# A change to a kernel

A Trainium2 kernel in raw Bass. Each change is traced through the code before it is run; then its result is given, and at the end why.

## The inputs

The reference program's inputs, by name, type and shape:

~~~text
L0_attn_x: float32 [8, 256, 128]
L0_attn_gamma: float32 [128]
L0_attn_beta: float32 [128]
L0_attn_w_qkv: float32 [384, 128]
L0_ffn_wq: float32 [128, 128]
L0_ffn_wk: float32 [32, 128]
L0_ffn_wv: float32 [32, 128]
L0_ffn_wo: float32 [128, 128]
L0_ffn_q_gain: float32 [16]
L0_ffn_k_gain: float32 [4]
L0_ffn_fc_s1: float32 [8, 128, 64]
L0_ffn_fc_s2: float32 [8, 512, 64]
L0_ffn_fc_mix: float32 [8, 512, 128]
L0_ffn_fc_logits: float32 [8]
L0_ffn_pj_s1: float32 [8, 512, 64]
L0_ffn_pj_s2: float32 [8, 128, 64]
L0_ffn_pj_mix: float32 [8, 128, 512]
L0_ffn_pj_logits: float32 [8]
~~~

## The kernel

This version passes the check below. Parts that the changes do not touch are left out, as marked.

~~~python
from contextlib import ExitStack
import concourse.bass as bass
from concourse import mybir
F32 = mybir.dt.float32
BF16 = mybir.dt.bfloat16
U32 = mybir.dt.uint32
ALU = mybir.AluOpType
ACT = mybir.ActivationFunctionType
AX_X = mybir.AxisListType.X
P = 128
BATCH, SEQ, E = 8, 256, 128
HEADS, KV_HEADS, D = 16, 4, 8
GROUPS, QUADS = 4, 4
STRIP = 32
STRIPS = SEQ // STRIP
STREAMS = 4
TURNS = BATCH // STREAMS
TILES = SEQ // P
NHT = TILES * (HEADS + KV_HEADS)
ROWS = 3 * STRIP
MROWS = ROWS + QUADS
HID, BLK, BANK, TOPK = 512, 64, 8, 2
NB_IN = {"fc": E // BLK, "pj": HID // BLK}
SCALE = float(D) ** -0.5
LN_EPS, RMS_EPS = 1e-5, 1e-6
CONSTS = {}
# ... lines 27 to 31 left out
CONST_COLS = _at
def score_units():
    units = []
    for s in (7, 6, 5, 4):
        units += [[(s, 0, 2, 0)], [(s, 2, 2, 0)]]
    units += [[(3, 0, 4, 0)], [(2, 0, 4, 0)], [(1, 0, 4, 0), (0, 0, 4, 256)]]
    return units
def prob_units():
    units = []
    for a, b in ((0, None), (1, 7), (2, 6), (3, 5)):
        for g in (0, 2):
            unit = [(a, g, 2, 0)]
            if b is not None:
                unit.append((b, g, 2, 2 * (SEQ - STRIP * a)))
            units.append(unit)
    units.append([(4, 0, 4, 0)])
    return units
S_UNITS, P_UNITS = score_units(), prob_units()
NS, NP = len(S_UNITS), len(P_UNITS)
S_RING, T_RING, P_RING = 3, 2, 4
BLOCK_TICKS = 14
CORES = 2 * STREAMS
T_START = 3
UNIT_AT = {0: 0, 1: 1, 2: 2, 4: 3, 5: 4, 7: 5, 8: 6, 10: 7, 11: 8}
PRODUCT_AT = {3: 0, 6: 1, 9: 2, 12: 3, 13: 4}
T_TICKS = 14
S_USES = NS + 1
_SPLIT = [(0, "act", "high"), (1, "dve", "resid"), (1, "sp", "rows_high"), (2, "act", "mid"), (3, "sp", "rows_mid"),
          (3, "dve", "low"), (4, "sp", "rows_low"), (7, "dve", "bd_q"), (8, "dve", "bd_k0"),
          (9, "act", "bd_k1_0"), (10, "act", "bd_k1_1"), (11, "act", "bd_k1_2"), (12, "act", "bd_k1_3")]
CHAINS = {
    "load": [(0, "sp", "load")],
    "front": [(0, "dve", "ln_stats"), (0, "pool", "ln_root"), (1, "dve", "ln_out"), (2, "pe", "tr"),
              (3, "dve", "xt"), (3, "pe", "proj"), (6, "pe", "proj_v"), (7, "act", "vbd")]
             + [(4 + t, e, s) for t, e, s in _SPLIT],
    "middle": [(0, "pe", "perm"), (1, "dve", "residual"), (1, "dve", "ln_stats"), (1, "pool", "ln_root"), (2, "dve", "ln_out"),
               (2, "act", "squares"), (3, "dve", "rms_var"), (3, "pool", "rms_root"), (4, "dve", "rms_hat"), (5, "pe", "tr"),
               (6, "act", "xt"), (6, "pe", "proj_tok"), (7, "act", "tok_copy"), (7, "pe", "proj_v"), (8, "act", "vbd"),
# ... lines 70 to 72 left out
    "end": [(0, "pe", "wo"), (1, "dve", "residual"), (1, "act", "squares"), (1, "pool", "sum2"), (2, "dve", "rms_var"),
            (2, "pool", "rms_root"), (3, "dve", "rms_hat"), (4, "pe", "tr"), (5, "act", "xt"), (5, "pe", "fc0"),
            (6, "act", "relu0"), (6, "pe", "fc1"), (7, "dve", "square0"), (7, "act", "relu1"), (8, "dve", "square1"),
            (8, "pe", "pj"), (9, "dve", "last_sum"), (9, "dve", "ln_stats"), (9, "pool", "ln_root"), (10, "dve", "ln_out"),
            (11, "sp", "store")],
    "fold": [(0, "pe", "s1_tr"), (1, "dve", "s1_copy")]
            + [(m + t, e, f"{s}{m}") for m in range(2 * TOPK) for t, e, s in ((1, "pe", "mix"), (2, "act", "copy_a"), (2, "dve", "copy_b"), (3, "sp", "roll"))]
            + [(7, "pe", "fold_fc"), (8, "sp", "negatives"), (9, "pe", "fold_pj"), (10, "dve", "fold_copy"), (10, "pe", "fold_end")],
}
BD_K1 = ("bd_k1_0", "bd_k1_1", "bd_k1_2", "bd_k1_3")
FRONT_STEPS = ("perm", "tr", "proj", "proj_v", "proj_tok", "tr_qk", "wo", "fc0", "fc1", "pj")
class Schedule:
    def __init__(self, chains, maxima, products):
        self.maxima, self.products = maxima, products
        steps = [(start + t, n, i, engine, step, (kind, q)) for n, (start, kind, q) in enumerate(chains)
                 for i, (t, engine, step) in enumerate(CHAINS[kind])]
        self.steps = sorted(steps, key=lambda s: s[:3])
        self.ticks = max([self.steps[-1][0] + 1] + [start + NS + 2 for start, _ in maxima])
        self.count, self.use, taken, used = {}, {}, {}, [0, 0]
        for _, _, _, _, step, key in self.steps:
            taken[step] = taken.get(step, 0) + 1
            self.count[step, key] = taken[step]
            if step in FRONT_STEPS:
                bank = sum(used) % 2
                used[bank] += 1
                self.use[step, key] = (bank, used[bank])
    def maxima_at(self, tick):
        return [(i, core, tick - start) for i, (start, core) in enumerate(self.maxima) if 0 <= tick - start <= NS + 1]
    def products_at(self, tick):
        return [(i, core, UNIT_AT.get(tick - start), PRODUCT_AT.get(tick - start))
                for i, (start, core) in enumerate(self.products) if 0 <= tick - start < T_TICKS]
    def at(self, tick, engine):
        return [(step, key) for t, _, _, e, step, key in self.steps if t == tick and e == engine]
PROLOGUE = Schedule([(0, "front", 0), (9, "front", 1), (8, "fold", 0)], [(18, CORES)], [])
LOOP = Schedule([(0, "front", 2), (BLOCK_TICKS - 2, "front", 3)]
                + [((q + 1) * BLOCK_TICKS + T_START + 1, "middle", q) for q in range(STREAMS)]
                + [((q + 5) * BLOCK_TICKS + T_START, "end", q) for q in range(STREAMS)]
                + [((q + 5) * BLOCK_TICKS + 5, "load", q) for q in range(STREAMS)]
                + [(5 * BLOCK_TICKS + 13, "front", 0), (6 * BLOCK_TICKS + 13, "front", 1)],
                [(n * BLOCK_TICKS, n + 1) for n in range(CORES)],
                [(n * BLOCK_TICKS + (T_START if n else 0), n) for n in range(CORES)])
def keys_of(s):
    return STRIP * (s + 1)
def queries_of(s):
    return SEQ - STRIP * s
def build(nc, io, out):
    with ExitStack() as ctx:
        def sb(name, shape, dt=F32):
            return ctx.enter_context(nc.sbuf_tensor(name, shape, dt))
        def psum(name, shape, dt=F32):
            return ctx.enter_context(nc.psum_tensor(name, shape, dt))
        def sem(name):
            return ctx.enter_context(nc.semaphore(name))
        front = psum("front", [P, 2, 512])
        score = psum("score", [P, S_RING, 512])
        score_t = psum("score_t", [P, T_RING, 512])
        pv_bank = psum("pv_bank", [P, 512])
        cst = sb("cst", [P, CONST_COLS])
        def const(name):
            return cst[:, CONSTS[name][0]:CONSTS[name][1]]
        setup_ctx = ExitStack()
        def ts(name, shape, dt=F32):
            return setup_ctx.enter_context(nc.sbuf_tensor(name, shape, dt))
# ... lines 136 to 149 left out
        minus_half = sb("minus_half", [P, NHT])
        k_bd = [[sb(f"k_bd{q}_{n}", [MROWS, GROUPS * STRIPS, P], BF16) for n in range(2)] for q in range(STREAMS)]
        v_bd = [sb(f"v_bd{q}", [P, STRIPS, GROUPS, STRIP]) for q in range(STREAMS)]
        def per_stream(name, shape, dt=F32):
            return [sb(f"{name}{q}", shape, dt) for q in first_streams]
        def streams():
            return {
                "x_hat": per_stream("x_hat", [P, TILES, E]),
                "x1": per_stream("x1_", [P, TILES, E]), "y1": per_stream("y1_", [P, TILES, E]), "x2": per_stream("x2_", [P, TILES, E]),
                "x_t": per_stream("x_t", [P, SEQ]), "y_t": per_stream("y_t", [P, SEQ]),
                "q_rows": per_stream("q_rows", [MROWS, 2, GROUPS, SEQ], BF16),
                "k_rows": per_stream("k_rows", [ROWS, GROUPS, SEQ], BF16),
                "q_bd": per_stream("q_bd", [ROWS, GROUPS * STRIPS, P], BF16),
                "bn": per_stream("bn", [P, TILES, 6]), "mv": per_stream("mv", [P, TILES, 2]),
                "var_ln": per_stream("var_ln", [P, TILES]), "rstd_ln": per_stream("rstd_ln", [P, TILES]),
                "sumsq": per_stream("sumsq", [P, TILES]), "var_rms": per_stream("var_rms", [P, TILES]),
                "rstd_rms": per_stream("rstd_rms", [P, TILES])}
        x_in = [sb(f"x_in{q}", [P, TILES, E]) for q in range(STREAMS)]
        first_streams = (0, 1)
        S = streams()
        parts = sb("parts", [P, 3, 2 * SEQ], BF16)
        qk_res = sb("qk_res", [P, 2 * SEQ])
# ... lines 172 to 196 left out
        first_streams = (2, 3)
        for name, tiles in streams().items():
            S[name] += tiles
        x_hat, x1, y1, x2, x_t, y_t = (S[n] for n in ("x_hat", "x1", "y1", "x2", "x_t", "y_t"))
        q_rows, k_rows, q_bd = (S[n] for n in ("q_rows", "k_rows", "q_bd"))
        bn, mv, var_ln, rstd_ln, sumsq, var_rms, rstd_rms = (S[n] for n in ("bn", "mv", "var_ln", "rstd_ln", "sumsq", "var_rms", "rstd_rms"))
        junk = sb("junk", [P, E])
        qk_tok, qk_sq, qk_n = (sb(n, [P, NHT * D]) for n in ("qk_tok", "qk_sq", "qk_n"))
        qk_c, qk_s = qk_tok, qk_sq
        head_ss, head_var, head_rt, head_rr, head_rg = (sb(n, [P, NHT]) for n in ("head_ss", "head_var", "head_rt", "head_rr", "head_rg"))
        rot = sb("rot", [P, 2 * SEQ])
        relu = sb("relu", [P, 2 * SEQ])
        hid_t = sb("hid_t", [P, 4, SEQ])
        probs = sb("probs", [P, P_RING, 512])
        rden = sb("rden", [P, SEQ])
        cst_in, wqkv_in, w_in, affine_in, gain_done, logit_in, bank_in = (sem(n) for n in (
            "cst_in", "wqkv_in", "w_in", "affine_in", "gain_in_done", "logit_in", "bank_in"))
        top_done, exp_done, coef_done, coefp_done, coefb_done = (sem(n) for n in ("top_done", "exp_done", "coef_done", "coefp_done", "coefb_done"))
# ... lines 215 to 217 left out
        pool_set, set_chain = sem("pool_set"), sem("set_chain")
        turn_sems = []
        def tsem(name):
            s = sem(name)
            turn_sems.append(s)
            return s
        done = {n: tsem(n + "_done") for n in (
            "ln_stats", "ln_root", "ln_out", "squares", "rms_var", "rms_root", "rms_hat", "high", "mid", "low",
            "vbd", "bd_q", "bd_k0", "bd_k1_3", "head_sums", "head_root", "head_norm", "rope_cos", "rope_sin", "rope_add",
            "sum2", "square0", "square1")}
        loaded = [tsem(f"loaded{q}") for q in range(STREAMS)]
        front_full = [tsem("front0_full"), tsem("front1_full")]
        front_read = [tsem("front0_read"), tsem("front1_read")]
        rows_q0, rows_k0, rows_p1, stored = (tsem(n) for n in ("rows_q0", "rows_k0", "rows_p1", "stored"))
        s_done, s_read, m_ready, m_in = (tsem(n) for n in ("s_done", "s_read", "m_ready", "m_in"))
        t_done, p_ready, pv_done, y_ready = (tsem(n) for n in ("t_done", "p_ready", "pv_done", "y_ready"))
        dve_order = tsem("dve_order")
        def flat(tile):
            return tile[:].rearrange("p t e -> p (t e)")
        def source(key):
            return "proj" if key[0] == "front" else "tr_qk"
        members = []
        def sync_setup(sp):
            sp.dma_start(logits[:, 0, :], io["fc_logits"].rearrange("(a b) -> a b", a=1)).then_inc(logit_in, 16)
            sp.dma_start(logits[:, 1, :], io["pj_logits"].rearrange("(a b) -> a b", a=1)).then_inc(logit_in, 16)
            sp.dma_start(cst[:], io["consts"]).then_inc(cst_in, 16)
            sp.dma_start(x_in[0][:], io["x"][0].rearrange("(t p) e -> p t e", p=P)).then_inc(loaded[0], 16)
            sp.dma_start(w_raw[:, 0:3, :], io["w_qkv"].rearrange("(s p) e -> p s e", p=P)).then_inc(wqkv_in, 16)
            sp.dma_start(gamma[:], io["gamma"].rearrange("(a b) -> a b", b=1)).then_inc(affine_in, 16)
            sp.dma_start(beta[:], io["beta"].rearrange("(a b) -> a b", b=1)).then_inc(affine_in, 16)
            sp.dma_start(w_raw[:, 3, :], io["wq"]).then_inc(w_in, 16)
            sp.dma_start(w_raw[:, 4, :], io["wo"]).then_inc(w_in, 16)
            sp.dma_start(wkv_raw[0:32, :], io["wk"]).then_inc(w_in, 16)
            sp.dma_start(wkv_raw[32:64, :], io["wv"]).then_inc(w_in, 16)
# ... lines 252 to 269 left out
            for q in range(1, STREAMS):
                sp.dma_start(x_in[q][:], io["x"][q].rearrange("(t p) e -> p t e", p=P)).then_inc(loaded[q], 16)
            sp.dma_start(gain_in[:, 0:HEADS], io["q_gain"].partition_broadcast(P)).then_inc(gain_done, 16)
            sp.dma_start(gain_in[:, HEADS:], io["k_gain"].partition_broadcast(P)).then_inc(gain_done, 16)
        def sync_negatives(sp):
            sp.wait_ge(b16_ready, 1)
            for q in range(STREAMS):
                for n in range(2):
                    src = negsel[ROWS:MROWS, :].rearrange("p (o n) -> p o n", o=1).to_broadcast([QUADS, GROUPS * STRIPS, P])
                    sp.dma_start(k_bd[q][n][ROWS:MROWS, :, :], src).then_inc(neg_in, 16)
        def pool_setup(pool):
            nc.gpsimd.memset(minus_half[:], -0.5).then_inc(pool_set, 1)
            for q in range(STREAMS):
                nc.gpsimd.memset(v_bd[q][:], 0.0).then_inc(pool_set, 1)
            pool.wait_ge(pool_set, 1 + STREAMS)
        def scalar_setup(act):
            act.wait_ge(coef_done, 1)
            nc.scalar.activation(coef_tmp[:, 1, :], coef_tmp[:, 0, :], ACT.Exp).then_inc(exp_done, 1)
            act.wait_ge(pool_set, 1 + STREAMS)
        def vector_setup(dve):
            n_chain = [0]
            def link(ins):
                n_chain[0] += 1
                ins.then_inc(set_chain, 1)
                dve.wait_ge(set_chain, n_chain[0])
            dve.wait_ge(logit_in, 32)
            for w in range(2):
                nc.vector.max(top_v[:, w, :], logits[:, w, :]).then_inc(set_chain, 1)
                n_chain[0] += 1
            dve.wait_ge(set_chain, n_chain[0])
# ... lines 300 to 304 left out
            link(nc.vector.reciprocal(coef[:, :, 0], coef_tmp[:, 2, :]))
            nc.vector.tensor_tensor(coef[:, :, 1], coef[:, :, 0], coef_tmp[:, 1, :], ALU.mult).then_inc(coef_done, 1)
            dve.wait_ge(cst_in, 16)
            nc.vector.tensor_copy(ident_b[:], const("ident"))
# ... lines 309 to 321 left out
        def vector_fold(dve, step):
            if step == "s1_copy":
                dve.wait_ge(w_tr, 1)
                nc.vector.tensor_copy(wqk_t[:, 0:P], score[:, 0, 0:128])
                nc.vector.tensor_copy(wqk_t[:, P:P + 32], score[:, 0, 128:160])
                for g in range(GROUPS):
                    nc.vector.tensor_copy(wv_t[1][:].rearrange("p (j g c) -> p j g c", j=4, g=4)[:, :, g, :],
                                          score[:, 0, 160:192].rearrange("p (j c) -> p j c", j=4))
                nc.vector.tensor_copy(wo_t[:], score[:, 0, 256:384]).then_inc(w_ready, 1)
                dve.wait_ge(coefp_done, 1)
                nc.vector.tensor_copy(coef_b[:], score[0:BLK, 2, 0:4]).then_inc(coefb_done, 1)
                dve.wait_ge(s1_tr, 1)
                for k in range(TOPK):
                    nc.vector.tensor_copy(fc_s1_t[k][:], pv_bank[0:BLK, k * P:(k + 1) * P])
                    ins = nc.vector.tensor_copy(pj_s1_t[k][:], score_t[0:BLK, k, :])
                ins.then_inc(s1_ready, 1)
                dve.wait_ge(coefb_done, 1)
            elif step == "fold_copy":
                dve.wait_ge(folded, 2)
                nc.vector.tensor_copy(w_fc[:], score_t[:, 0, :])
                nc.vector.tensor_copy(w_pj[:].rearrange("p t n -> p (t n)"), pv_bank[:]).then_inc(fold_read, 1)
                for name, full in (("cos", cos_t), ("sin", sin_t)):
                    for t in range(TILES):
                        one = const(name)[:, t * D:(t + 1) * D].rearrange("p (o c) -> p o c", o=1)
                        nc.vector.tensor_copy(full[:, t * P:(t + 1) * P].rearrange("p (h c) -> p h c", c=D),
                                              one.to_broadcast([P, HEADS, D]))
                        nc.vector.tensor_copy(full[:, SEQ + t * 32:SEQ + (t + 1) * 32].rearrange("p (h c) -> p h c", c=D),
                                              one.to_broadcast([P, KV_HEADS, D]))
                dve.wait_ge(gain_done, 32)
                for at, h, src in ((0, HEADS, gain_in[:, 0:HEADS]), (TILES * HEADS, KV_HEADS, gain_in[:, HEADS:])):
                    ins = nc.vector.tensor_copy(gain[:, at:at + TILES * h].rearrange("p (t h) -> p t h", t=TILES),
                                                src.rearrange("p (o h) -> p o h", o=1).to_broadcast([P, TILES, h]))
                ins.then_inc(fold_read, 1)
                dve.wait_ge(fold_read, 2)
            else:
                m = int(step[-1])
                dve.wait_ge(mixed, m + 1)
                if m >= 2:
                    dve.wait_ge(roll_in[m - 2], 16)
                for rep in range(2):
                    ins = nc.vector.tensor_scalar(twice_at(m, 1, rep), mixed_at(m, 1), coef_b[:, m:m + 1], None, ALU.mult)
                ins.then_inc(read_b, 1)
        def scalar_fold(act, step):
            m = int(step[-1])
            act.wait_ge(coefb_done, 1)
            act.wait_ge(mixed, m + 1)
            if m >= 2:
                act.wait_ge(roll_in[m - 2], 16)
            for rep in range(2):
                ins = nc.scalar.activation(twice_at(m, 0, rep), mixed_at(m, 0), ACT.Copy, scale=coef_b[:, m:m + 1])
            ins.then_inc(read_a, 1)
        def sync_fold(sp, step):
            if step == "negatives":
                return sync_negatives(sp)
            m = int(step[-1])
            sp.wait_ge(read_a, m + 1)
            sp.wait_ge(read_b, m + 1)
            n_in = NB_IN["fc"] if m < 2 else NB_IN["pj"]
            shift = (members[m] % n_in) * (1024 // n_in)
            both = twice[m % 2][:].rearrange("p a n -> p (a n)")
            sp.dma_start(rolled[m][:], both[:, bass.ds(shift, 1024)]).then_inc(roll_in[m], 16)
        def mix_bank(m, half):
            return (score if m % 2 == 0 else score_t)[0:BLK, half, :]
        def mixed_at(m, half):
            if m < 2:
                return mix_bank(m, half).rearrange("p (g t e) -> p g t e", g=2, t=4)
            return mix_bank(m, half).rearrange("p (g e) -> p g e", g=8)
        def twice_at(m, half, rep):
            if m < 2:
                return twice[m % 2][:, rep, :].rearrange("p (g t h e) -> p g t h e", g=2, t=4, h=2)[:, :, :, half, :]
            return twice[m % 2][:, rep, :].rearrange("p (g h e) -> p g h e", g=8, h=2)[:, :, half, :]
# ... lines 393 to 460 left out
        def sync_program(sp, plan, x_rows, o_rows):
            for tick in range(plan.ticks):
                for step, key in plan.at(tick, "sp"):
                    kind, q = key
                    n = plan.count[step, key]
                    if kind == "fold":
                        sync_fold(sp, step)
                    elif step == "load":
                        if q < 2:
                            sp.wait_ge(y_ready, STREAMS + q + 1)
                        else:
                            bank, use = plan.use["perm", ("middle", q)]
                            sp.wait_ge(front_read[bank], use)
                        sp.dma_start(x_in[q][:], x_rows[q]).then_inc(loaded[q], 16)
                    elif step == "store":
                        sp.wait_ge(done["ln_out"], plan.count["ln_out", key])
                        sp.dma_start(o_rows[q], x2[q][:]).then_inc(stored, 16)
                    else:
                        name, moves = {
                            "rows_high": ("high", ((q_rows, 0, 0, 0), (q_rows, 0, 1, 0), (k_rows, 0, 0, 0), (k_rows, 0, 2, 0))),
                            "rows_mid": ("mid", ((q_rows, 0, 2, 1), (k_rows, 0, 1, 1))),
                            "rows_low": ("low", ((k_rows, 1, 0, 0), (k_rows, 1, 1, 1), (k_rows, 1, 2, 2),
                                                 (q_rows, 1, 0, 2), (q_rows, 1, 1, 1), (q_rows, 1, 2, 0)))}[step]
                        sp.wait_ge(done[name], plan.count[name, key])
                        if step == "rows_low" and n > 1:
                            sp.wait_ge(done["bd_k1_3"], n - 1)
                        for rows, n_pass, block, part in moves:
                            signal = rows_p1 if n_pass else (rows_q0 if rows is q_rows else rows_k0)
                            at = SEQ if rows is q_rows else 0
                            if rows is q_rows:
                                dst = q_rows[q][:, n_pass]
                            else:
                                dst = k_rows_p1[:] if n_pass else k_rows[q][:]
                            sp.dma_start(dst[32 * block:32 * block + 32], parts[:, part, at:at + SEQ]).then_inc(signal, 16)
                for i, core, u in plan.maxima_at(tick):
                    if u == NS + 1:
                        sp.wait_ge(s_read, (i + 1) * S_USES)
                        for j in range(QUADS):
                            sp.dma_start(q_rows[core % STREAMS][ROWS + j:ROWS + j + 1].rearrange("p a g (s n) -> p (a g s) n", n=STRIP),
                                         mx_t[:, STRIP * j:STRIP * j + STRIP]).then_inc(m_in, 16)
            sp.wait_ge(m_in, 64 * len(plan.maxima))
            for q in range(STREAMS):
                sp.wait_ge(loaded[q], 16)
            if plan.products:
                sp.wait_ge(stored, 16 * STREAMS)
        def pool_program(pool, plan):
            for tick in range(plan.ticks):
                for step, key in plan.at(tick, "pool"):
                    kind, q = key
                    if step == "ln_root":
                        pool.wait_ge(done["ln_stats"], plan.count["ln_stats", key])
                        nc.gpsimd.tensor_tensor(rstd_ln[q][:], var_ln[q][:], minus_half[:, 0:TILES], ALU.pow).then_inc(done[step], 1)
                    elif step == "rms_root":
                        pool.wait_ge(done["rms_var"], plan.count["rms_var", key])
                        nc.gpsimd.tensor_tensor(rstd_rms[q][:], var_rms[q][:], minus_half[:, 0:TILES], ALU.pow).then_inc(done[step], 1)
                    elif step == "rope_cos":
                        pool.wait_ge(done["head_norm"], plan.count["head_norm", key])
                        nc.gpsimd.tensor_tensor(qk_c[:], qk_n[:], cos_t[:], ALU.mult).then_inc(done[step], 1)
                    elif step == "rope_add":
                        pool.wait_ge(done["rope_cos"], plan.count["rope_cos", key])
                        pool.wait_ge(done["rope_sin"], plan.count["rope_sin", key])
                        nc.gpsimd.tensor_tensor(rot[:, SEQ:].rearrange("p (a c g) -> p a g c", c=D, g=4),
                                                qk_c[:, 0:SEQ].rearrange("p (a g c) -> p a g c", g=4, c=D),
                                                qk_s[:, 0:SEQ].rearrange("p (a g c) -> p a g c", g=4, c=D), ALU.add)
                        keys = [t[:, SEQ:].rearrange("p (a o c) -> p a o c", o=1, c=D).to_broadcast([P, 2 * QUADS, GROUPS, D]) for t in (qk_c, qk_s)]
                        nc.gpsimd.tensor_tensor(rot[:, 0:SEQ].rearrange("p (a c g) -> p a g c", c=D, g=4), keys[0], keys[1], ALU.add).then_inc(done[step], 1)
                    else:
                        bank, n = plan.use["wo", key]
                        pool.wait_ge(front_read[bank], n)
                        nc.gpsimd.tensor_tensor(flat(x1[q]), flat(x2[q]), flat(y1[q]), ALU.add).then_inc(done[step], 1)
        def scalar_program(act, plan):
            for tick in range(plan.ticks):
# ... lines 533 to 602 left out
                for step, key in plan.at(tick, "act"):
                    if step in BD_K1:
# ... lines 605 to 609 left out
                        if j == QUADS - 1:
                            ins.then_inc(done[step], 1)
        def vector_program(dve, plan):
            n_order = [0]
            def link(ins):
                n_order[0] += 1
                ins.then_inc(dve_order, 1)
                dve.wait_ge(dve_order, n_order[0])
            def step_of(step, key):
                kind, q = key
                if kind == "fold":
                    vector_fold(dve, step)
                elif step == "ln_stats":
                    if kind == "front":
                        if q < 2:
                            dve.wait_ge(loaded[q], 16)
                        src = x_in[q]
                    else:
                        src = x1[q]
                    for t in range(TILES):
                        ins = nc.vector.bn_stats(bn[q][:, t, :], src[:, t, :])
                    link(ins)
                    for t in range(TILES):
                        ins = nc.vector.bn_aggr(mv[q][:, t, :], bn[q][:, t, :])
                    link(ins)
                    nc.vector.tensor_scalar(var_ln[q][:], mv[q][:, :, 1], LN_EPS, None, ALU.add).then_inc(done[step], 1)
                elif step == "ln_out":
                    src, dst = {"front": (x_in, x_hat), "middle": (x1, y1), "end": (x1, x2)}[kind]
                    dve.wait_ge(done["ln_root"], plan.count["ln_root", key])
                    for t in range(TILES):
                        ins = nc.vector.tensor_scalar(dst[q][:, t, :], src[q][:, t, :], mv[q][:, t, 0:1], rstd_ln[q][:, t:t + 1],
                                                      ALU.subtract, ALU.mult)
                    ins.then_inc(done[step], 1)
                elif step == "rms_var":
                    dve.wait_ge(done["squares"], TILES * plan.count["squares", key])
                    nc.vector.tensor_scalar(var_rms[q][:], sumsq[q][:], 1.0 / E, RMS_EPS, ALU.mult, ALU.add).then_inc(done[step], 1)
                elif step == "rms_hat":
                    dve.wait_ge(done["rms_root"], plan.count["rms_root", key])
                    src = y1[q] if kind == "middle" else x2[q]
                    for t in range(TILES):
                        ins = nc.vector.tensor_scalar(x_hat[q][:, t, :], src[:, t, :], rstd_rms[q][:, t:t + 1], None, ALU.mult)
                    ins.then_inc(done[step], 1)
                elif step == "xt":
                    bank, use = plan.use["tr", key]
                    dve.wait_ge(front_full[bank], use)
                    nc.vector.tensor_scalar(x_t[q][:], front[:, bank, 0:SEQ], gamma[:, 0:1], beta[:, 0:1], ALU.mult, ALU.add).then_inc(front_read[bank], 1)
                elif step == "residual":
                    bank, use = plan.use["perm" if kind == "middle" else "wo", key]
                    a, dst = (x_in, x1) if kind == "middle" else (y1, x2)
                    dve.wait_ge(front_full[bank], use)
                    nc.vector.tensor_tensor(flat(dst[q]), flat(a[q]), front[:, bank, 0:SEQ], ALU.add).then_inc(front_read[bank], 1)
                    dve.wait_ge(front_read[bank], use)
                elif step == "last_sum":
# ... lines 663 to 704 left out
            for tick in range(plan.ticks):
# ... lines 706 to 708 left out
                for i, core, u in plan.maxima_at(tick):
                    use = i * S_USES + min(u, NS)
                    if u < NS:
                        dve.wait_ge(s_done, use + 1)
                        for strip, g0, ng, off in S_UNITS[u]:
                            w = keys_of(strip)
                            ins = nc.vector.tensor_reduce(mx[:, g0:g0 + ng, strip],
                                                          score[:, use % S_RING, off:off + ng * w].rearrange("p (g k) -> p g k", g=ng),
                                                          AX_X, ALU.max)
                        ins.then_inc(s_read, 1)
                    elif u == NS:
                        dve.wait_ge(s_read, use)
# ... lines 721 to 723 left out
                    else:
                        dve.wait_ge(s_done, use + 1)
                        if i:
                            dve.wait_ge(m_in, 64 * i)
                        nc.vector.tensor_copy(mx_t[:], score[0:64, use % S_RING, 0:64].bitcast(BF16)).then_inc(s_read, 1)
                for i, core, _, pr in plan.products_at(tick):
                    if pr == 4:
                        dve.wait_ge(pv_done, (i + 1) * 5)
                        link(nc.vector.reciprocal(rden[:], pv_bank[:, SEQ:]))
                        nc.vector.tensor_tensor(y_t[core % STREAMS][:], pv_bank[:, 0:SEQ], rden[:], ALU.mult).then_inc(y_ready, 1)
                for step, key in plan.at(tick, "dve"):
                    if step in ("bd_q", "bd_k0"):
                        step_of(step, key)
        def tensor_program(pe, plan):
            ident = const("ident")
            def made_by(core):
                if core < 2:
                    return None
                return ("middle" if STREAMS <= core < CORES else "front", core % STREAMS)
            def scores(i, core, u):
                q, use = core % STREAMS, i * S_USES + u
                if u == 0 and made_by(core):
                    pe.wait_ge(done["bd_k0"], plan.count["bd_k0", made_by(core)])
                if use >= S_RING:
                    pe.wait_ge(s_read, use - S_RING + 1)
# ... lines 749 to 784 left out
            def product(core, pr):
# ... lines 786 to 788 left out
                if pr == 0:
                    if core:
                        pe.wait_ge(y_ready, core)
                    if made_by(core):
                        bank, use = plan.use["proj_v", made_by(core)]
# ... lines 794 to 806 left out
            def step_of(step, key):
                kind, q = key
                bank, use = plan.use[step, key]
                dst = front[:, bank, :]
                if step == "perm":
                    pe.wait_ge(y_ready, q + 1)
                elif step == "wo":
                    pe.wait_ge(y_ready, STREAMS + q + 1)
                elif step == "tr":
                    stage = "ln_out" if kind == "front" else "rms_hat"
                    pe.wait_ge(done[stage], plan.count[stage, key])
                elif step in ("proj", "proj_v", "proj_tok", "fc0", "fc1"):
                    b, u = plan.use["tr", key]
                    pe.wait_ge(front_read[b], u)
                elif step == "tr_qk":
                    pe.wait_ge(done["rope_add"], plan.count["rope_add", key])
                elif step == "pj":
                    pe.wait_ge(done["square1"], plan.count["square1", key])
                if use > 1:
                    pe.wait_ge(front_read[bank], use - 1)
                layer = 0 if kind == "front" else 1
                if step in ("perm", "tr", "wo", "pj", "proj_tok"):
                    for t in range(TILES):
                        cols = slice(t * P, (t + 1) * P)
                        if step == "perm":
                            mm = pe.transpose(dst[:, cols], y_t[q][:, cols], const("perm"))
                        elif step == "tr":
                            mm = pe.transpose(dst[:, cols], x_hat[q][:, t, :], ident)
                        elif step == "wo":
                            mm = pe.matmul(dst[:, cols], y_t[q][:, cols], wo_t[:], start=(t == 0), stop=True, skip_group_check=True)
                        elif step == "proj_tok":
                            pe.matmul(dst[:, cols], x_t[q][:, cols], wqk_t[:, 0:P], start=(t == 0), stop=True, skip_group_check=True)
                            mm = pe.matmul(dst[:, SEQ + t * 32:SEQ + (t + 1) * 32], x_t[q][:, cols], wqk_t[:, P:], start=False, stop=True, skip_group_check=True)
                        else:
                            for h in range(4):
                                mm = pe.matmul(dst[:, cols], hid_t[:, h, cols], w_pj[:, h, :], start=(t == 0 and h == 0), stop=(h == 3), skip_group_check=True)
                elif step == "proj":
                    pe.matmul(dst[:, 0:SEQ], wk_t[:], x_t[q][:], start=True, stop=True, skip_group_check=True)
                    mm = pe.matmul(dst[:, SEQ:], wq_t[:], x_t[q][:], start=False, stop=True, skip_group_check=True)
                elif step == "tr_qk":
                    for t in range(2 * TILES):
                        mm = pe.transpose(dst[:, t * P:(t + 1) * P], rot[:, t * P:(t + 1) * P], ident)
                elif step == "proj_v":
                    for s in range(STRIPS):
                        for j in range(QUADS):
                            mm = pe.matmul(dst[32 * j:32 * j + 32, s * 32:s * 32 + 32], x_t[q][:, STRIP * s:STRIP * s + STRIP],
                                           wv_t[layer][:, 32 * j:32 * j + 32], start=True, stop=True, skip_group_check=True)
                else:
                    for i in range(2):
                        h = 2 * int(step[-1]) + i
                        mm = pe.matmul(dst[:, i * SEQ:(i + 1) * SEQ], w_fc[:, h * P:(h + 1) * P], x_t[q][:], start=(i == 0), stop=True, skip_group_check=True)
                mm.then_inc(front_full[bank], 1)
# ... lines 859 to 878 left out
        def clear_turn():
            with nc.Block() as block:
                @block.sync
                def _(sp):
                    for s in turn_sems[0::5]:
                        sp.sem_clear(s)
                @block.gpsimd
                def _(pool):
                    for s in turn_sems[1::5]:
                        pool.sem_clear(s)
                @block.scalar
                def _(act):
                    for s in turn_sems[2::5]:
                        act.sem_clear(s)
                @block.vector
                def _(dve):
                    for s in turn_sems[3::5]:
                        dve.sem_clear(s)
                @block.tensor
                def _(pe):
                    for s in turn_sems[4::5]:
                        pe.sem_clear(s)
        x_flat = io["x"].rearrange("b n e -> (b n) e")
        o_flat = out.rearrange("b n e -> (b n) e")
        def rows_at(ap, at):
            return ap[bass.ds(at, SEQ)].rearrange("(t p) e -> p t e", p=P)
        with nc.Block() as block:
            @block.sync
            def _(sp):
                sync_setup(sp)
                sync_program(sp, PROLOGUE, None, None)
                sp.wait_ge(neg_in, 16 * 2 * STREAMS)
            @block.gpsimd
            def _(pool):
                pool_setup(pool)
                pool_program(pool, PROLOGUE)
            @block.scalar
            def _(act):
                scalar_setup(act)
                scalar_program(act, PROLOGUE)
            @block.vector
            def _(dve):
                vector_setup(dve)
                vector_program(dve, PROLOGUE)
            @block.tensor
            def _(pe):
                tensor_setup(pe)
                tensor_program(pe, PROLOGUE)
        clear_turn()
        with nc.Fori(0, TURNS) as turn:
            here = turn * (STREAMS * SEQ)
            after = (turn * (STREAMS * SEQ) + STREAMS * SEQ) % (BATCH * SEQ)
            x_rows = [rows_at(x_flat, after + q * SEQ) for q in range(STREAMS)]
            o_rows = [rows_at(o_flat, here + q * SEQ) for q in range(STREAMS)]
            with nc.Block() as block:
                @block.sync
                def _(sp):
                    sync_program(sp, LOOP, x_rows, o_rows)
                @block.gpsimd
                def _(pool):
                    pool_program(pool, LOOP)
                @block.scalar
                def _(act):
                    scalar_program(act, LOOP)
                @block.vector
                def _(dve):
                    vector_program(dve, LOOP)
                @block.tensor
                def _(pe):
                    tensor_program(pe, LOOP)
            clear_turn()
_INS = {"x": "L0_attn_x", "gamma": "L0_attn_gamma", "beta": "L0_attn_beta", "w_qkv": "L0_attn_w_qkv",
        "wq": "L0_ffn_wq", "wk": "L0_ffn_wk", "wv": "L0_ffn_wv", "wo": "L0_ffn_wo",
        "q_gain": "L0_ffn_q_gain", "k_gain": "L0_ffn_k_gain",
        "fc_s1": "L0_ffn_fc_s1", "fc_s2": "L0_ffn_fc_s2", "fc_mix": "L0_ffn_fc_mix", "fc_logits": "L0_ffn_fc_logits",
# ... lines 954 to 957 left out
    def part(name):
        return c[:, CONSTS[name][0]:CONSTS[name][1]]
# ... lines 960 to 977 left out
def kernel(**inputs):
# ... lines 979 to 984 left out
    for name, given in _INS.items():
        a = _np.ascontiguousarray(inputs[given])
        arrays[f"in_{name}"] = a
        io[name] = nc.dram_tensor(f"in_{name}", a.shape, _mybir.dt.from_np(a.dtype), kind="ExternalInput").ap()
    arrays["in_consts"] = _constants()
    io["consts"] = nc.dram_tensor("in_consts", (P, CONST_COLS), _mybir.dt.float32, kind="ExternalInput").ap()
    out = nc.dram_tensor("out_x", (BATCH, SEQ, E), _mybir.dt.float32, kind="ExternalOutput").ap()
# ... lines 992 to 995 left out
~~~

## The check

Each version is built for the chip and then run in the instruction-level simulator with its race detector on. The run must end, and the outputs must be finite and agree with the reference within bounds. A version can fail by a data race, a semaphore race, a deadlock, NaN or inf, wrong values, a read of memory that it has not written, or a refusal by the build. The simulator fills memory that was never written with NaN and refuses most reads of bytes that still belong to an earlier tile.

## Change 1, to the kernel above

~~~diff
--- before.py
+++ after.py
@@ -57,13 +57,13 @@
 T_TICKS = 14
 S_USES = NS + 1
 _SPLIT = [(0, "act", "high"), (1, "dve", "resid"), (1, "sp", "rows_high"), (2, "act", "mid"), (3, "sp", "rows_mid"),
-          (3, "dve", "low"), (4, "sp", "rows_low"), (7, "dve", "bd_q"), (8, "dve", "bd_k0"),
+          (3, "dve", "low"), (4, "sp", "rows_low"), (6, "dve", "bd_q"), (7, "dve", "bd_k0"),
           (9, "act", "bd_k1_0"), (10, "act", "bd_k1_1"), (11, "act", "bd_k1_2"), (12, "act", "bd_k1_3")]
 CHAINS = {
     "load": [(0, "sp", "load")],
     "front": [(0, "dve", "ln_stats"), (0, "pool", "ln_root"), (1, "dve", "ln_out"), (2, "pe", "tr"),
-              (3, "dve", "xt"), (3, "pe", "proj"), (6, "pe", "proj_v"), (7, "act", "vbd")]
-             + [(4 + t, e, s) for t, e, s in _SPLIT],
+              (3, "dve", "xt"), (4, "pe", "proj"), (6, "pe", "proj_v"), (7, "act", "vbd")]
+             + [(5 + t, e, s) for t, e, s in _SPLIT],
     "middle": [(0, "pe", "perm"), (1, "dve", "residual"), (1, "dve", "ln_stats"), (1, "pool", "ln_root"), (2, "dve", "ln_out"),
                (2, "act", "squares"), (3, "dve", "rms_var"), (3, "pool", "rms_root"), (4, "dve", "rms_hat"), (5, "pe", "tr"),
                (6, "act", "xt"), (6, "pe", "proj_tok"), (7, "act", "tok_copy"), (7, "pe", "proj_v"), (8, "act", "vbd"),
@@ -73,8 +73,8 @@
     "end": [(0, "pe", "wo"), (1, "dve", "residual"), (1, "act", "squares"), (1, "pool", "sum2"), (2, "dve", "rms_var"),
             (2, "pool", "rms_root"), (3, "dve", "rms_hat"), (4, "pe", "tr"), (5, "act", "xt"), (5, "pe", "fc0"),
             (6, "act", "relu0"), (6, "pe", "fc1"), (7, "dve", "square0"), (7, "act", "relu1"), (8, "dve", "square1"),
-            (8, "pe", "pj"), (9, "dve", "last_sum"), (9, "dve", "ln_stats"), (9, "pool", "ln_root"), (10, "dve", "ln_out"),
-            (11, "sp", "store")],
+            (9, "pe", "pj"), (10, "dve", "last_sum"), (10, "dve", "ln_stats"), (10, "pool", "ln_root"), (11, "dve", "ln_out"),
+            (12, "sp", "store")],
     "fold": [(0, "pe", "s1_tr"), (1, "dve", "s1_copy")]
             + [(m + t, e, f"{s}{m}") for m in range(2 * TOPK) for t, e, s in ((1, "pe", "mix"), (2, "act", "copy_a"), (2, "dve", "copy_b"), (3, "sp", "roll"))]
             + [(7, "pe", "fold_fc"), (8, "sp", "negatives"), (9, "pe", "fold_pj"), (10, "dve", "fold_copy"), (10, "pe", "fold_end")],
@@ -83,11 +83,12 @@
 FRONT_STEPS = ("perm", "tr", "proj", "proj_v", "proj_tok", "tr_qk", "wo", "fc0", "fc1", "pj")
 class Schedule:
     def __init__(self, chains, maxima, products):
+        self.keys = [(kind, q) for _, kind, q in chains]
         self.maxima, self.products = maxima, products
         steps = [(start + t, n, i, engine, step, (kind, q)) for n, (start, kind, q) in enumerate(chains)
                  for i, (t, engine, step) in enumerate(CHAINS[kind])]
         self.steps = sorted(steps, key=lambda s: s[:3])
-        self.ticks = max([self.steps[-1][0] + 1] + [start + NS + 2 for start, _ in maxima])
+        self.ticks = max([self.steps[-1][0] + 1] + [start + NS + 2 for start, _ in maxima] + [start + T_TICKS for start, _ in products])
         self.count, self.use, taken, used = {}, {}, {}, [0, 0]
         for _, _, _, _, step, key in self.steps:
             taken[step] = taken.get(step, 0) + 1
@@ -104,13 +105,15 @@
     def at(self, tick, engine):
         return [(step, key) for t, _, _, e, step, key in self.steps if t == tick and e == engine]
 PROLOGUE = Schedule([(0, "front", 0), (9, "front", 1), (8, "fold", 0)], [(18, CORES)], [])
-LOOP = Schedule([(0, "front", 2), (BLOCK_TICKS - 2, "front", 3)]
+CARRIED = STREAMS - 1
+LOOP = Schedule([(0, "end", CARRIED), (0, "front", 2), (BLOCK_TICKS - 1, "front", 3)]
                 + [((q + 1) * BLOCK_TICKS + T_START + 1, "middle", q) for q in range(STREAMS)]
-                + [((q + 5) * BLOCK_TICKS + T_START, "end", q) for q in range(STREAMS)]
-                + [((q + 5) * BLOCK_TICKS + 5, "load", q) for q in range(STREAMS)]
-                + [(5 * BLOCK_TICKS + 13, "front", 0), (6 * BLOCK_TICKS + 13, "front", 1)],
+                + [((q + 5) * BLOCK_TICKS + T_START, "end", q) for q in range(CARRIED)]
+                + [((5 + min(q, 1)) * BLOCK_TICKS + 5, "load", q) for q in range(STREAMS)]
+                + [(5 * BLOCK_TICKS + 12, "front", 0), (6 * BLOCK_TICKS + 12, "front", 1)],
                 [(n * BLOCK_TICKS, n + 1) for n in range(CORES)],
                 [(n * BLOCK_TICKS + (T_START if n else 0), n) for n in range(CORES)])
+EPILOGUE = Schedule([(0, "end", CARRIED)], [], [])
 def keys_of(s):
     return STRIP * (s + 1)
 def queries_of(s):
@@ -155,16 +158,18 @@
         def streams():
             return {
                 "x_hat": per_stream("x_hat", [P, TILES, E]),
-                "x1": per_stream("x1_", [P, TILES, E]), "y1": per_stream("y1_", [P, TILES, E]), "x2": per_stream("x2_", [P, TILES, E]),
-                "x_t": per_stream("x_t", [P, SEQ]), "y_t": per_stream("y_t", [P, SEQ]),
+                "x1": per_stream("x1_", [P, TILES, E]), "x2": per_stream("x2_", [P, TILES, E]),
+                "x_t": per_stream("x_t", [P, SEQ]),
                 "q_rows": per_stream("q_rows", [MROWS, 2, GROUPS, SEQ], BF16),
                 "k_rows": per_stream("k_rows", [ROWS, GROUPS, SEQ], BF16),
                 "q_bd": per_stream("q_bd", [ROWS, GROUPS * STRIPS, P], BF16),
-                "bn": per_stream("bn", [P, TILES, 6]), "mv": per_stream("mv", [P, TILES, 2]),
-                "var_ln": per_stream("var_ln", [P, TILES]), "rstd_ln": per_stream("rstd_ln", [P, TILES]),
                 "sumsq": per_stream("sumsq", [P, TILES]), "var_rms": per_stream("var_rms", [P, TILES]),
                 "rstd_rms": per_stream("rstd_rms", [P, TILES])}
         x_in = [sb(f"x_in{q}", [P, TILES, E]) for q in range(STREAMS)]
+        y1 = [sb(f"y1_{q}", [P, TILES, E]) for q in range(STREAMS)]
+        y_t = [sb(f"y_t{q}", [P, SEQ]) for q in range(STREAMS)]
+        bn, mv, var_ln, rstd_ln = ([sb(f"{n}{q}", [P, TILES] + w) for q in range(2 * STREAMS)]
+                                   for n, w in (("bn", [6]), ("mv", [2]), ("var_ln", []), ("rstd_ln", [])))
         first_streams = (0, 1)
         S = streams()
         parts = sb("parts", [P, 3, 2 * SEQ], BF16)
@@ -197,9 +202,9 @@
         first_streams = (2, 3)
         for name, tiles in streams().items():
             S[name] += tiles
-        x_hat, x1, y1, x2, x_t, y_t = (S[n] for n in ("x_hat", "x1", "y1", "x2", "x_t", "y_t"))
+        x_hat, x1, x2, x_t = (S[n] for n in ("x_hat", "x1", "x2", "x_t"))
         q_rows, k_rows, q_bd = (S[n] for n in ("q_rows", "k_rows", "q_bd"))
-        bn, mv, var_ln, rstd_ln, sumsq, var_rms, rstd_rms = (S[n] for n in ("bn", "mv", "var_ln", "rstd_ln", "sumsq", "var_rms", "rstd_rms"))
+        sumsq, var_rms, rstd_rms = (S[n] for n in ("sumsq", "var_rms", "rstd_rms"))
         junk = sb("junk", [P, E])
         qk_tok, qk_sq, qk_n = (sb(n, [P, NHT * D]) for n in ("qk_tok", "qk_sq", "qk_n"))
         qk_c, qk_s = qk_tok, qk_sq
@@ -208,7 +213,6 @@
         relu = sb("relu", [P, 2 * SEQ])
         hid_t = sb("hid_t", [P, 4, SEQ])
         probs = sb("probs", [P, P_RING, 512])
-        rden = sb("rden", [P, SEQ])
         cst_in, wqkv_in, w_in, affine_in, gain_done, logit_in, bank_in = (sem(n) for n in (
             "cst_in", "wqkv_in", "w_in", "affine_in", "gain_in_done", "logit_in", "bank_in"))
         top_done, exp_done, coef_done, coefp_done, coefb_done = (sem(n) for n in ("top_done", "exp_done", "coef_done", "coefp_done", "coefb_done"))
@@ -234,6 +238,8 @@
         dve_order = tsem("dve_order")
         def flat(tile):
             return tile[:].rearrange("p t e -> p (t e)")
+        def stats_of(key):
+            return key[1] + (STREAMS if key[0] == "front" else 0)
         def source(key):
             return "proj" if key[0] == "front" else "tr_qk"
         members = []
@@ -281,7 +287,9 @@
             nc.gpsimd.memset(minus_half[:], -0.5).then_inc(pool_set, 1)
             for q in range(STREAMS):
                 nc.gpsimd.memset(v_bd[q][:], 0.0).then_inc(pool_set, 1)
-            pool.wait_ge(pool_set, 1 + STREAMS)
+            nc.gpsimd.memset(y1[CARRIED][:], 0.0).then_inc(pool_set, 1)
+            nc.gpsimd.memset(y_t[CARRIED][:], 0.0).then_inc(pool_set, 1)
+            pool.wait_ge(pool_set, 3 + STREAMS)
         def scalar_setup(act):
             act.wait_ge(coef_done, 1)
             nc.scalar.activation(coef_tmp[:, 1, :], coef_tmp[:, 0, :], ACT.Exp).then_inc(exp_done, 1)
@@ -498,18 +506,20 @@
                         for j in range(QUADS):
                             sp.dma_start(q_rows[core % STREAMS][ROWS + j:ROWS + j + 1].rearrange("p a g (s n) -> p (a g s) n", n=STRIP),
                                          mx_t[:, STRIP * j:STRIP * j + STRIP]).then_inc(m_in, 16)
-            sp.wait_ge(m_in, 64 * len(plan.maxima))
-            for q in range(STREAMS):
-                sp.wait_ge(loaded[q], 16)
-            if plan.products:
-                sp.wait_ge(stored, 16 * STREAMS)
+            if plan.maxima:
+                sp.wait_ge(m_in, 64 * len(plan.maxima))
+                for q in range(STREAMS):
+                    sp.wait_ge(loaded[q], 16)
+            if plan is not PROLOGUE:
+                sp.wait_ge(stored, 16 * sum(kind == "end" for kind, _ in plan.keys))
         def pool_program(pool, plan):
             for tick in range(plan.ticks):
                 for step, key in plan.at(tick, "pool"):
                     kind, q = key
                     if step == "ln_root":
+                        st = stats_of(key)
                         pool.wait_ge(done["ln_stats"], plan.count["ln_stats", key])
-                        nc.gpsimd.tensor_tensor(rstd_ln[q][:], var_ln[q][:], minus_half[:, 0:TILES], ALU.pow).then_inc(done[step], 1)
+                        nc.gpsimd.tensor_tensor(rstd_ln[st][:], var_ln[st][:], minus_half[:, 0:TILES], ALU.pow).then_inc(done[step], 1)
                     elif step == "rms_root":
                         pool.wait_ge(done["rms_var"], plan.count["rms_var", key])
                         nc.gpsimd.tensor_tensor(rstd_rms[q][:], var_rms[q][:], minus_half[:, 0:TILES], ALU.pow).then_inc(done[step], 1)
@@ -617,6 +627,7 @@
                 dve.wait_ge(dve_order, n_order[0])
             def step_of(step, key):
                 kind, q = key
+                st = stats_of(key)
                 if kind == "fold":
                     vector_fold(dve, step)
                 elif step == "ln_stats":
@@ -627,17 +638,17 @@
                     else:
                         src = x1[q]
                     for t in range(TILES):
-                        ins = nc.vector.bn_stats(bn[q][:, t, :], src[:, t, :])
+                        ins = nc.vector.bn_stats(bn[st][:, t, :], src[:, t, :])
                     link(ins)
                     for t in range(TILES):
-                        ins = nc.vector.bn_aggr(mv[q][:, t, :], bn[q][:, t, :])
+                        ins = nc.vector.bn_aggr(mv[st][:, t, :], bn[st][:, t, :])
                     link(ins)
-                    nc.vector.tensor_scalar(var_ln[q][:], mv[q][:, :, 1], LN_EPS, None, ALU.add).then_inc(done[step], 1)
+                    nc.vector.tensor_scalar(var_ln[st][:], mv[st][:, :, 1], LN_EPS, None, ALU.add).then_inc(done[step], 1)
                 elif step == "ln_out":
                     src, dst = {"front": (x_in, x_hat), "middle": (x1, y1), "end": (x1, x2)}[kind]
                     dve.wait_ge(done["ln_root"], plan.count["ln_root", key])
                     for t in range(TILES):
-                        ins = nc.vector.tensor_scalar(dst[q][:, t, :], src[q][:, t, :], mv[q][:, t, 0:1], rstd_ln[q][:, t:t + 1],
+                        ins = nc.vector.tensor_scalar(dst[q][:, t, :], src[q][:, t, :], mv[st][:, t, 0:1], rstd_ln[st][:, t:t + 1],
                                                       ALU.subtract, ALU.mult)
                     ins.then_inc(done[step], 1)
                 elif step == "rms_var":
@@ -729,8 +740,9 @@
                 for i, core, _, pr in plan.products_at(tick):
                     if pr == 4:
                         dve.wait_ge(pv_done, (i + 1) * 5)
-                        link(nc.vector.reciprocal(rden[:], pv_bank[:, SEQ:]))
-                        nc.vector.tensor_tensor(y_t[core % STREAMS][:], pv_bank[:, 0:SEQ], rden[:], ALU.mult).then_inc(y_ready, 1)
+                        y = y_t[core % STREAMS]
+                        link(nc.vector.reciprocal(y[:], pv_bank[:, SEQ:]))
+                        nc.vector.tensor_tensor(y[:], pv_bank[:, 0:SEQ], y[:], ALU.mult).then_inc(y_ready, 1)
                 for step, key in plan.at(tick, "dve"):
                     if step in ("bd_q", "bd_k0"):
                         step_of(step, key)
@@ -810,7 +822,7 @@
                 dst = front[:, bank, :]
                 if step == "perm":
                     pe.wait_ge(y_ready, q + 1)
-                elif step == "wo":
+                elif step == "wo" and q != CARRIED:
                     pe.wait_ge(y_ready, STREAMS + q + 1)
                 elif step == "tr":
                     stage = "ln_out" if kind == "front" else "rms_hat"
@@ -929,7 +941,8 @@
             here = turn * (STREAMS * SEQ)
             after = (turn * (STREAMS * SEQ) + STREAMS * SEQ) % (BATCH * SEQ)
             x_rows = [rows_at(x_flat, after + q * SEQ) for q in range(STREAMS)]
-            o_rows = [rows_at(o_flat, here + q * SEQ) for q in range(STREAMS)]
+            before = (turn * (STREAMS * SEQ) + (BATCH - STREAMS) * SEQ) % (BATCH * SEQ)
+            o_rows = [rows_at(o_flat, (before if q == CARRIED else here) + q * SEQ) for q in range(STREAMS)]
             with nc.Block() as block:
                 @block.sync
                 def _(sp):
@@ -947,6 +960,22 @@
                 def _(pe):
                     tensor_program(pe, LOOP)
             clear_turn()
+        with nc.Block() as block:
+            @block.sync
+            def _(sp):
+                sync_program(sp, EPILOGUE, None, [rows_at(o_flat, (BATCH - STREAMS + q) * SEQ) for q in range(STREAMS)])
+            @block.gpsimd
+            def _(pool):
+                pool_program(pool, EPILOGUE)
+            @block.scalar
+            def _(act):
+                scalar_program(act, EPILOGUE)
+            @block.vector
+            def _(dve):
+                vector_program(dve, EPILOGUE)
+            @block.tensor
+            def _(pe):
+                tensor_program(pe, EPILOGUE)
 _INS = {"x": "L0_attn_x", "gamma": "L0_attn_gamma", "beta": "L0_attn_beta", "w_qkv": "L0_attn_w_qkv",
         "wq": "L0_ffn_wq", "wk": "L0_ffn_wk", "wv": "L0_ffn_wv", "wo": "L0_ffn_wo",
         "q_gain": "L0_ffn_q_gain", "k_gain": "L0_ffn_k_gain",
~~~

### Trace

**Step 1. The hunks.**
1. `_SPLIT`: `bd_q` 7→6, `bd_k0` 8→7. Front chain: `proj` 3→4, split offset 4→5. Touches `front` bank order, `parts`, `q_bd`, `k_bd`.
2. End chain: `pj`, `last_sum`, `ln_stats`, `ln_root`, `ln_out`, `store` one tick later.
3. `Schedule`: adds `keys`; `ticks` covers products.
4. `LOOP`: ("end", 3) at tick 0, front 3 at 13, loads at 75, 89, 89, 89, fronts 0 and 1 at 82 and 96; adds `EPILOGUE`.
5. Allocation: `y1`, `y_t` for four streams and eight statistics sets move ahead of the first streams.
6. Unpacking follows; `rden` is removed.
7. `stats_of`.
8. `pool_setup`: memsets of `y1[3]`, `y_t[3]`; `pool_set` reaches 7.
9. Tail waits of `sync_program` on `m_in`, `loaded`, `stored`.
10. `ln_root`, `ln_stats`, `ln_out` index by `st`.
11. Reciprocal and product in place in `y_t`.
12. `wo` drops its `y_ready` wait for q = 3.
13. `o_rows[3]` uses `before`; epilogue block.

**Step 2. Tick counts.** `S_UNITS` has 8 + 3 = 11 units, so NS = 11, S_USES = 12. Steps end at tick 113 (front 1: 96 + 5 + 12). Product 7 starts at 101, so `ticks` = 115 and its pr 4 at tick 114 is issued. Middles start at 18, 32, 46, 60; ends 0 to 2 at 73, 87, 101.

**Step 3. `pool_set` count.** Unchanged line: `act.wait_ge(pool_set, 1 + STREAMS)` = 5. The first five Pool increments are `minus_half` and the four `v_bd` memsets; the two new memsets are issued after them and raise the count to 6 and 7. Can a new memset supply one of the five? The Trainium skill, page "GPSIMD Engine Reference", states that a Pool instruction completes when all eight cores are done and that each core takes its share in sequence. The sixth therefore cannot complete before the fifth, and 5 still means the `v_bd` memsets. Both targets are SBUF fp32, legal for GpSimd. `pool.wait_ge(pool_set, 3 + STREAMS)` holds the block open until they land.

**Step 4. First trip of the carried chain.** Are all operands written? `wo` reads `y_t[3]` (zeros), `residual` reads `y1[3]` (zeros) and writes `x2[3]` = 0. `rms_var` gives 1e-6, the root 1000, `x_hat[3]` = 0. `sum2` writes `x1[3]` from `x2[3]` and `y1[3]`. `ln_stats` uses set 3, variance + 1e-5, finite. `y1[3]` and `y_t[3]` are now allocated before the `first_streams = (2, 3)` call, so the prologue memsets do not fall in bytes freed by lines 172 to 196, which are left out. No NaN follows from printed lines.

**Step 5. Output rows.** Turn 0: `before` = (0 + 1024) % 2048 = 1024, plus 768 gives batch 7, which receives zeros. Turn 1: `before` = 2048 % 2048 = 0, batch 3, the right place for turn 0's stream 3. The epilogue writes (4 + 3)·256, batch 7. The two writes to batch 7 are separated by `sp.wait_ge(stored, ...)`: LOOP has four "end" keys, 64, matching four stores; the epilogue waits for 16 after `clear_turn()`. `wo` for q = 3 without its wait reads `y_t[3]` written in the previous block.

**Step 6. The moved loads.** Load 3 at tick 89 waits on `front_read` of middle 3's `perm`, incremented by the `residual` that last reads `x_in[3]` at tick 61. Load 2 is likewise closed. Each has its own `loaded[q]`, and the tail waits for all four when `plan.maxima` is non-empty. Loads 0 and 1 keep ticks 75 and 89; `y_ready` 5 and 6 come at ticks 72 and 86, earlier in VectorE's queue.

**Step 7. In-place division.** `link(reciprocal(y, ...))` orders the write before the read. Does the reciprocal overwrite `y_t` still being read? Core 3 (tick 58) follows carried `wo` through `front_full` and `residual` at tick 1. Core 7 follows middle 3's `perm` the same way. Core 4 follows middle 0's `perm`. `tensor_tensor` takes one PSUM input and one SBUF input, as before, elementwise and fully aligned.

**Step 8. Bank order in the prologue.** Bank = index mod 2 in sorted order. Front 0: `tr` (2) bank 0, `proj` (4) bank 1, `proj_v` (6) bank 0; front 1 repeats at 11, 13, 15 on banks 1, 0, 1. `proj_v` at 6 waits for `xt`'s read; `tr` at 11 waits for the last reader of `proj`, `resid` at tick 6 or thereabouts. `rows_low` of front 1 (tick 18) waits for `bd_k1_3` of front 0 (tick 17), earlier on ScalarE. Front 1's `high` (tick 14) overwrites `parts` after front 0's `bd_k0` at 12; the waits there are in left-out lines.

**Step 9. Bank order in the loop's first ticks.** Sorted by (tick, chain): `wo` e3 (0, bank 0), `tr` f2 (2, b1), `tr` e3 (4, b0), `proj` f2 (4, b1), `fc0` (5, b0), `fc1` (6, b1), `proj_v` f2 (6, b0), `pj` (9, b1). Each readers' tick: `residual` 1, `xt` 3, `xt` 5 on ScalarE, `high` 5 and `resid` 6, `relu0` 6, `relu1` 7, `vbd` 7, `last_sum` 10. `fc1` at tick 6 waits for `front_read[1]` ≥ 2, the release of `proj`. If `resid` (VectorE, tick 6) releases it, it depends on `high` (ScalarE, tick 5), which follows `xt` e3 and needs only `proj`, issued earlier on TensorE. No cycle forms. `square0` at 7 needs `relu0`, fed by `fc0`. `pj` needs `square1` (8), needing `relu1`, fed by `fc1`.

**Step 10. Late fronts against ends.** Front 0 at 82 with end 0 at 73: `pj` e0 at 82, `last_sum` and `ln_stats` at 83; front 0's `ln_stats` at 82, `ln_out` at 83. Both belong to q = 0; `stats_of` gives sets 4 and 0, so the statistics no longer collide. `x_hat[0]`: end 0's `tr` reads it at 77; front `ln_out` writes it at 83. Ordered? VectorE's `square0` (80) follows `relu0`, `fc0`, hence `tr`. `x_t[0]`: `fc1` reads at 79; `xt` writes at 85 after waiting for a later TensorE transpose's completion. Counts: at tick 83 the end chain sorts before the front, so `ln_stats` e0 precedes `ln_out` f0; `ln_root` counts follow the Pool order 82, 83.

**Step 11. Carried end against front 3.** Front 3 starts at 13. `x_hat[3]` is written at 14, last read by `tr` e3 at 4. `x2[3]` is read by the store at tick 12 and next written by `residual` in the next block, after the `stored` wait; middle's `rms_hat` reads `y1`, not `x2`.

**Step 12. Later block-diagonal steps.** `bd_k0` stays at front + 12: front 2 at 12, scores of core 2 at 14; front 0 at 94, core 8 scores at 98. `bd_k1_3` moves to +17: front 2 at 17, products of core 2 at 31. Front 0 (99) precedes front 1's `rows_low` (105). Front 3 spans `parts` from tick 18 to 22 while middle 0's split ticks are in lines 70 to 72, left out; the `_SPLIT` shift there cannot be traced.

**Step 13. Space.** Growth is four small statistics sets less `rden` (1 KiB); about 2 KiB moves from the second allocation to the first. The total cannot be formed.

**Step 14. Forecast.** No printed line yields a certain fault. The riskiest new access is carried `wo` reading `y_t[3]` with no wait, closed by the block boundary and `pool.wait_ge(pool_set, 3 + STREAMS)`. Remaining doubt lies in unseen ScalarE and split-step waits under shifted ticks, which could give a race or a cycle. A pass is the likelier outcome.

Verdict before the run: it passes the check (chance of passing: 57 in 100).

### Result

The version passed the check.

## Why change 1 passed

A near version failed with a data race:

~~~text
RaceCondition: Single-core race (core 0)
WRITE(var_ln0) without proper synchronization with prior op READ(var_ln0) which is Pool instruction #42, but this WRITE is only synchronized with Pool instructions through #41.
Prior Instruction I-1155 :  PL TensorTensor wait:S[ln_stats_done]>=8 out=[dt.float32@rstd_ln0_set:[[2, 128], [1, 2]]] in=[dt.float32@var_ln0_set:[[2, 128], [1, 2]], dt.float32@minus_half_set:[[40, 128], [1, 2]]] op=AluOpType.pow  update:S[ln_root_done]++1
[cut]
~~~

From that version to this one (the hunks that bear on the fault; 3 others are left out):

~~~diff
--- before.py
+++ after.py
@@ -164,6 +164,4 @@
                 "k_rows": per_stream("k_rows", [ROWS, GROUPS, SEQ], BF16),
                 "q_bd": per_stream("q_bd", [ROWS, GROUPS * STRIPS, P], BF16),
-                "bn": per_stream("bn", [P, TILES, 6]), "mv": per_stream("mv", [P, TILES, 2]),
-                "var_ln": per_stream("var_ln", [P, TILES]), "rstd_ln": per_stream("rstd_ln", [P, TILES]),
                 "sumsq": per_stream("sumsq", [P, TILES]), "var_rms": per_stream("var_rms", [P, TILES]),
                 "rstd_rms": per_stream("rstd_rms", [P, TILES])}
@@ -171,4 +169,6 @@
         y1 = [sb(f"y1_{q}", [P, TILES, E]) for q in range(STREAMS)]
         y_t = [sb(f"y_t{q}", [P, SEQ]) for q in range(STREAMS)]
+        bn, mv, var_ln, rstd_ln = ([sb(f"{n}{q}", [P, TILES] + w) for q in range(2 * STREAMS)]
+                                   for n, w in (("bn", [6]), ("mv", [2]), ("var_ln", []), ("rstd_ln", [])))
         first_streams = (0, 1)
         S = streams()
@@ -205,5 +205,5 @@
         x_hat, x1, x2, x_t = (S[n] for n in ("x_hat", "x1", "x2", "x_t"))
         q_rows, k_rows, q_bd = (S[n] for n in ("q_rows", "k_rows", "q_bd"))
-        bn, mv, var_ln, rstd_ln, sumsq, var_rms, rstd_rms = (S[n] for n in ("bn", "mv", "var_ln", "rstd_ln", "sumsq", "var_rms", "rstd_rms"))
+        sumsq, var_rms, rstd_rms = (S[n] for n in ("sumsq", "var_rms", "rstd_rms"))
         junk = sb("junk", [P, E])
         qk_tok, qk_sq, qk_n = (sb(n, [P, NHT * D]) for n in ("qk_tok", "qk_sq", "qk_n"))
@@ -240,4 +239,6 @@
         def flat(tile):
             return tile[:].rearrange("p t e -> p (t e)")
+        def stats_of(key):
+            return key[1] + (STREAMS if key[0] == "front" else 0)
         def source(key):
             return "proj" if key[0] == "front" else "tr_qk"
@@ -517,6 +518,7 @@
                     kind, q = key
                     if step == "ln_root":
+                        st = stats_of(key)
                         pool.wait_ge(done["ln_stats"], plan.count["ln_stats", key])
-                        nc.gpsimd.tensor_tensor(rstd_ln[q][:], var_ln[q][:], minus_half[:, 0:TILES], ALU.pow).then_inc(done[step], 1)
+                        nc.gpsimd.tensor_tensor(rstd_ln[st][:], var_ln[st][:], minus_half[:, 0:TILES], ALU.pow).then_inc(done[step], 1)
                     elif step == "rms_root":
                         pool.wait_ge(done["rms_var"], plan.count["rms_var", key])
@@ -626,4 +628,5 @@
             def step_of(step, key):
                 kind, q = key
+                st = stats_of(key)
                 if kind == "fold":
                     vector_fold(dve, step)
@@ -636,15 +639,15 @@
                         src = x1[q]
                     for t in range(TILES):
-                        ins = nc.vector.bn_stats(bn[q][:, t, :], src[:, t, :])
+                        ins = nc.vector.bn_stats(bn[st][:, t, :], src[:, t, :])
                     link(ins)
                     for t in range(TILES):
-                        ins = nc.vector.bn_aggr(mv[q][:, t, :], bn[q][:, t, :])
+                        ins = nc.vector.bn_aggr(mv[st][:, t, :], bn[st][:, t, :])
                     link(ins)
-                    nc.vector.tensor_scalar(var_ln[q][:], mv[q][:, :, 1], LN_EPS, None, ALU.add).then_inc(done[step], 1)
+                    nc.vector.tensor_scalar(var_ln[st][:], mv[st][:, :, 1], LN_EPS, None, ALU.add).then_inc(done[step], 1)
                 elif step == "ln_out":
                     src, dst = {"front": (x_in, x_hat), "middle": (x1, y1), "end": (x1, x2)}[kind]
                     dve.wait_ge(done["ln_root"], plan.count["ln_root", key])
                     for t in range(TILES):
-                        ins = nc.vector.tensor_scalar(dst[q][:, t, :], src[q][:, t, :], mv[q][:, t, 0:1], rstd_ln[q][:, t:t + 1],
+                        ins = nc.vector.tensor_scalar(dst[q][:, t, :], src[q][:, t, :], mv[st][:, t, 0:1], rstd_ln[st][:, t:t + 1],
                                                       ALU.subtract, ALU.mult)
                     ins.then_inc(done[step], 1)
~~~

The tight place is ticks 82 and 83 of `LOOP`. Front 0 now starts at 82, and end 0's `ln_stats` moved to 73 + 10 = 83. End 0's chain sorts first, so VectorE issues front 0's `ln_stats` (82), end 0's `ln_stats` (83), and only then front 0's `ln_out` with its `dve.wait_ge(done["ln_root"], ...)`.

The rule comes from the code and the message: VectorE may rewrite `var_ln` only after a wait covering GpSimd's read. `stats_of` removes the reuse with `key[1] + (STREAMS if key[0] == "front" else 0)`, set 4 for front 0 and set 0 for end 0.

The near version indexed by `q`. Its message names a Pool `pow` reading `var_ln0` under `ln_stats_done>=8`. The printed `ln_stats` steps fall at ticks 0, 10, 13, 19, 33, 47, 61, 82, so the eighth is front 0's. The writer is cut from the message. The only printed write of `var_ln` is `tensor_scalar(var_ln[q][:], ...)`, and at these ticks the next one for stream 0 is end 0's, at 83. The same order would overwrite `mv[q]` before front 0's `ln_out` reads it, giving wrong values on any schedule (not run).

The original kernel also indexed by `q`, but end 0's `ln_out` (83), with its wait, preceded front 0's `ln_stats` (83). The simulator pass settles nothing about the chip.

The trace in hindsight. Step 10 decided it: ticks 82 and 83, the sort order, and sets 4 and 0 all recount correctly. Step 14 ranked the carried `wo` read as riskiest, while the near version's run shows the statistics collision as the demonstrated risk.

Step 13 is false at "about 2 KiB moves": `y1` and `y_t` of streams 2 and 3 are four tiles of 1024 bytes per partition, 4 KiB.

Steps 4, 8, 9 and 12 rested on left-out lines: the setup allocation, the waits on `parts`, the guess that `resid` releases `proj`'s bank, and the middle split ticks. The pass settles, for the simulator, that these give no race, cycle or refusal for space.

To carry over. When a retiming makes two chains of the same stream overlap in a tick-scheduled raw Bass kernel, list each engine's sorted order at the overlap. For every scratch tile indexed by stream, check that a wait, an explicit drain or a block boundary covering its earlier reads precedes the next write, or that the chains use separate tiles.
